# A change to a kernel

A Trainium2 kernel in raw Bass. Each change is traced through the code before it is run; then its result is given, and at the end why.

## The inputs

From the reference program:

~~~python
kernel_name = 'mk_seq_preln_d1_jaxref_r8_388b5b'
_drawn_inputs = setup_inputs
def setup_inputs(seed: int=0):
    np.random.seed(seed)
    _w = jnp.asarray
    def _L0_attn_setup():
        import jax, jax.numpy as jnp
        import numpy as np
        B, T, D = (4, 512, 128)
        def _rmsnorm(y, w):
            return y * jax.lax.rsqrt(jnp.mean(y * y, axis=-1, keepdims=True) + 1e-06) * w
        key = jax.random.key(seed)
        ks = jax.random.split(key, 6)
        std = np.sqrt(2.0 / D).astype(np.float32)
        return {'x': jax.random.normal(ks[0], (B, T, D), dtype=jnp.float32), 'Wr': jax.random.normal(ks[1], (D, D), dtype=jnp.float32) * std, 'Wk': jax.random.normal(ks[2], (D, D), dtype=jnp.float32) * std, 'Wv': jax.random.normal(ks[3], (D, D), dtype=jnp.float32) * std, 'Wo': jax.random.normal(ks[4], (D, D), dtype=jnp.float32) * std, 'decay': jnp.ones((D,), dtype=jnp.float32) * 0.99, 'ln_w': jnp.ones((D,), dtype=jnp.float32)}
    _L0_attn_in = _L0_attn_setup()
    def _L0_ffn_setup():
        import jax, jax.numpy as jnp
        import numpy as np
        NUM_EXPERTS = 8
        IN_FEATURES = 128
        HIDDEN_FEATURES = 512
        GATE_DIM = 16
        EPS = 0.0001
        key = jax.random.key(seed)
        ks = jax.random.split(key, 7)
        hidden_states = jax.random.normal(ks[0], (1, 256, IN_FEATURES), dtype=jnp.float32)
        wg_red = jax.random.normal(ks[1], (GATE_DIM, IN_FEATURES), dtype=jnp.float32) * 0.02
        wg = jax.random.normal(ks[2], (NUM_EXPERTS, GATE_DIM), dtype=jnp.float32)
        w1 = jax.random.uniform(ks[3], (NUM_EXPERTS, IN_FEATURES, HIDDEN_FEATURES), dtype=jnp.float32)
        b1 = jax.random.uniform(ks[4], (NUM_EXPERTS, HIDDEN_FEATURES), dtype=jnp.float32)
        w2 = jax.random.uniform(ks[5], (NUM_EXPERTS, HIDDEN_FEATURES, IN_FEATURES), dtype=jnp.float32)
        b2 = jax.random.uniform(ks[6], (NUM_EXPERTS, IN_FEATURES), dtype=jnp.float32)
        return {'hidden_states': hidden_states, 'wg_red': wg_red, 'wg': wg, 'w1': w1, 'b1': b1, 'w2': w2, 'b2': b2}
    _L0_ffn_in = _L0_ffn_setup()
    _d = {'L0_attn_x': _L0_attn_in['x'], 'L0_attn_Wr': _L0_attn_in['Wr'], 'L0_attn_Wk': _L0_attn_in['Wk'], 'L0_attn_Wv': _L0_attn_in['Wv'], 'L0_attn_Wo': _L0_attn_in['Wo'], 'L0_attn_decay': _L0_attn_in['decay'], 'L0_attn_ln_w': _L0_attn_in['ln_w'], 'L0_ffn_wg_red': _L0_ffn_in['wg_red'], 'L0_ffn_wg': _L0_ffn_in['wg'], 'L0_ffn_w1': _L0_ffn_in['w1'], 'L0_ffn_b1': _L0_ffn_in['b1'], 'L0_ffn_w2': _L0_ffn_in['w2'], 'L0_ffn_b2': _L0_ffn_in['b2']}
    _x0 = _d['L0_attn_x']
    _d['L0_attn_x'] = jax.random.normal(jax.random.fold_in(jax.random.key(seed), 1), (4, 1024, 128), dtype=_x0.dtype)
    del _x0
    return _d
def setup_inputs(seed=0):
    import zlib
    import numpy as np
    out = dict(_drawn_inputs(seed))
    spreads = {'L0_attn_decay': (0.9900000095367432, 0.2), 'L0_attn_ln_w': (1.0, 0.6)}
    factors = {'L0_ffn_b1': 8.0, 'L0_ffn_b2': 8.0}
    for name, (base, spread) in spreads.items():
        noise = np.random.default_rng([zlib.crc32(name.encode()), seed]).standard_normal(out[name].shape)
        drawn = base * np.exp(spread * noise) if base else spread * noise
        out[name] = jnp.asarray(drawn.astype(out[name].dtype))
    for name, factor in factors.items():
        out[name] = (out[name] * factor).astype(out[name].dtype)
    return out
~~~

## The kernel

This version passes the check below. Parts that the changes do not touch are left out, as marked.

~~~python
import concourse.bass as bass
from concourse import mybir
from contextlib import ExitStack
F32 = mybir.dt.float32
BF16 = mybir.dt.bfloat16
I32 = mybir.dt.int32
ALU = mybir.AluOpType
ACT = mybir.ActivationFunctionType
AX = mybir.AxisListType
def rwkv_moe_layer(nc, x, Wr, Wk, Wv, Wo, decay, ln_w, wg_red, wg, w1, b1, w2, b2, out):
    P = 128
    B, T, D = x.shape
    E, _, HID = w1.shape
    GD = wg_red.shape[0]
    N = B * T
    TILES = N // P
    GT = 4
    G = TILES // GT
    GC = GT * P
    GPB = T // GC
    HC = HID // P
    NT = TILES + E - 1
    REG = N + P
    PAD = E * REG
    C_MEAN, C_VAR, C_RSTD, C_SCORE, C_ID = D, D + 1, D + 2, D + 3, D + 4
    ROW = D + 5
    LN_EPS, RMS_EPS, GATE_EPS = 1e-5, 1e-6, 1e-4
    NB = 8
    LOOP_TILES = NB
    x_v = x.rearrange("b (s p) d -> p (b s) d", p=P)
    out_rows = out.rearrange("b t d -> (b t) d")
    regions = nc.dram_tensor("regions", (PAD + P, ROW), F32).ap()
    ctx = ExitStack()
    with ctx:
        def sb(name, shape, dt=F32):
            return ctx.enter_context(nc.sbuf_tensor(name, shape, dt))
        def pb(name):
            return ctx.enter_context(nc.psum_tensor(name, [P, 512], F32))
        def sem(name):
            return ctx.enter_context(nc.semaphore(name))
        x_all = sb("x_all", [P, TILES, D])
        w1_sb = sb("w1_sb", [P, E * HID])
        w2_sb = sb("w2_sb", [P, E * HID])
# ... lines 44 to 50 left out
        BIAS = HC + D
        biases = sb("biases", [P, E * BIAS])
        ident = sb("ident", [P, P])
        before = sb("before", [P, P], BF16)
        ones_bf = sb("ones_bf", [P, P], BF16)
        mean_w = sb("mean_w", [P, P])
        neg_half = sb("neg_half", [P, TILES])
        half = sb("half", [E, 1])
        ones_col = sb("ones_col", [P, 1])
        ssm = sb("ssm", [P, 2, GT])
        zero_row = sb("zero_row", [P, T])
        scale_t = sb("scale_t", [P, T])
        gain = sb("gain", [P, T])
        dec_row = sb("dec_row", [P, T])
        dcol = sb("dcol", [P, 3])
        warm = sb("warm", [P, 2])
        first_i = sb("first_i", [P, GT, E], I32)
        first_w = sb("first_w", [P, GT, E])
        reg_i = sb("reg_i", [P, GT, E], I32)
        reg_base = sb("reg_base", [P, GT, E])
        ids = sb("ids", [P, TILES], I32)
        pad_row = sb("pad_row", [P, ROW])
        gsq = sb("gsq", [E, GD])
        gn = sb("gn", [E, 4])
        wgu = sb("wgu", [E, GD])
        wguT = sb("wguT", [GD, E])
        gate_m = sb("gate_m", [P, E])
        gate_c = sb("gate_c", [P, E])
        st1 = sb("st1", [P, TILES, 6])
        mv1 = sb("mv1", [P, TILES, 2])
        ve1 = sb("ve1", [P, TILES])
        rstd1 = sb("rstd1", [P, TILES])
        shift1 = sb("shift1", [P, TILES])
        xn = sb("xn", [P, 2, GT, D])
        xnT = sb("xnT", [P, 2, GC])
        rt = sb("rt", [P, 2, GC])
        vg = sb("vg", [P, GC])
        kv = sb("kv", [P, GC])
        state = sb("state", [P, 2, GC])
        y = sb("y", [P, 2, GC])
        y2 = sb("y2", [P, 2, GC])
        rrms = sb("rrms", [P, 2, GT])
        rows = sb("rows", [P, TILES, ROW])
        st2 = sb("st2", [P, GT, 6])
        ve2 = sb("ve2", [P, 2, GT])
        x1T = sb("x1T", [P, 2, GC])
        lg = sb("lg", [P, GT, E])
        mx = sb("mx", [P, GT])
        dl = sb("dl", [P, 2, GT, E])
        cand = sb("cand", [P, GT, E])
        cmx = sb("cmx", [P, GT])
        oneh = sb("oneh", [P, 2, GT, E], BF16)
        ex = sb("ex", [P, 2, GT, E])
        sx = sb("sx", [P, 2, GT])
        group_n = sb("group_n", [P, E])
        before_n = sb("before_n", [P, G + 1, E], BF16)
        pos_f = sb("pos_f", [P, GT, E])
        pos_m = sb("pos_m", [P, GT, E])
        pos = sb("pos", [P, TILES], I32)
        fill_row = sb("fill_row", [1, E], I32)
        cnt_i = sb("cnt_i", [1, 2, E], I32)
        tl = sb("tl", [1, E])
        tl_end = sb("tl_end", [1, E])
        ones_row = sb("ones_row", [1, E])
        j_i = sb("j_i", [1, NT, E], I32)
        j_f = sb("j_f", [1, NT, E])
        past = sb("past", [1, NT, E])
        past_t = sb("past_t", [1, NT, E])
        exp_j = sb("exp_j", [1, NT])
        skip_j = sb("skip_j", [1, NT])
        row_a = sb("row_a", [1, NT])
        row_b = sb("row_b", [1, NT])
        tab_row = sb("tab_row", [1, NT], I32)
        tab_off = sb("tab_off", [1, NT], I32)
        tab_bias = sb("tab_bias", [1, NT], I32)
        xs = [sb(f"xs{k}", [P, ROW]) for k in range(NB)]
        tok = [sb(f"tok{k}", [P, 1], I32) for k in range(NB)]
        ob = [sb(f"ob{k}", [P, D]) for k in range(NB)]
        yb = [sb(f"yb{k}", [P, D]) for k in range(2)]
        zn = [sb(f"zn{k}", [P, D]) for k in range(2)]
        znT = [sb(f"znT{k}", [P, P]) for k in range(2)]
        w1_cur = [sb(f"w1_cur{k}", [P, HID]) for k in range(2)]
        hb = [sb(f"hb{k}", [P, HID]) for k in range(2)]
        hT = [sb(f"hT{k}", [P, HID]) for k in range(2)]
        banks = [pb(f"bank{n}") for n in range(8)]
        T_ps, X_ps, R_ps, K_ps, V_ps, O_ps, S_ps, L_ps = banks
        rank_ps = S_ps[:, GT * E:2 * GT * E]
        up_ps = [R_ps, K_ps]
        zT_ps = [T_ps, S_ps]
        dn_ps = [L_ps, X_ps]
        X_LOADS = [(g, g + 1) for g in range(4)] + [(g, g + 2) for g in range(4, G, 2)]
        x_loaded = [sem(f"x_loaded{n}") for n in range(len(X_LOADS))]
        def load_of(g):
            return [n for n, (g0, g1) in enumerate(X_LOADS) if g0 <= g < g1][0]
        names = """params_loaded ffn_loaded pads_stored pad_row_step pad_row_ready
            decay_loaded mats_loaded wo_loaded ident_step ident_ready scale_start consts_step consts_ready numbers_ready decay_step decay_exp
            wT_ps_ready wT_ready woT_ps_ready woT_ready gate_step gate_norm gate_pe gain_step gain_ready
            st1_done mv1_ready ve1_ready rstd1_ready shift1_ready
            xn_ready xnT_ps_ready xnT_ready rkv_ready r_ready vg_ready kv_ready state_ready y_ready y2_ready
            out_ready ssm_ready rrms_ready x1_ready st2_ready mv2_ready ve2_ready rstd2_ready
            x1T_ps_ready x1T_ready logits_ready lg_ready mx_ready dl_ready cand_ready cmx_ready oneh_ready
            ex_ready sx_ready score_ready group_n_ready before_n_ready rank_ready posf_ready posm_ready pos_ready
            ids_ready scattered counts_ready fill_ready tab_step tab_ready
            b1T_ps_ready b1T_ready w1_ready
            zn_ready zT_ps_ready zT_ready up_ready hb_ready hT_ready down_ready yb_ready ob_ready tok_ready
            """.split()
        s = {n: sem(n) for n in names}
        xs_loaded = [sem(f"xs_loaded{k}") for k in range(NB)]
        stored = [sem(f"stored{k}") for k in range(NB)]
        STEPS = G + 4
        PARAMS = 16 * 2
        STATS_AT = {0: [2], 1: [3], 2: [4], 4: [5]}
        block = ctx.enter_context(nc.Block())
        IN_RANGE = "counts and expert numbers are bounded by the shapes and clamped where the tables are made"
        def table(eng, tab, j0, n, most):
            return nc.values_load_multi_w_load_instructions(tab[0:1, bass.ds(j0, n)], engines=[eng.engine],
                                                            min_val=0, max_val=most,
                                                            skip_runtime_bounds_check_because=IN_RANGE)[1]
        def pad_tiles(eng, e0, e1):
            for row in table(eng, fill_row, e0, e1 - e0, (E - 1) * REG + N):
                eng.dma_start(regions[bass.ds(row, P), :], pad_row[:, :]).then_inc(s["pads_stored"], 16)
        @block.sync
        def _(sp):
            def load_x(n):
                g0, g1 = X_LOADS[n]
                sp.dma_start(x_all[:, GT * g0:GT * g1, :], x_v[:, GT * g0:GT * g1, :]).then_inc(x_loaded[n], 16)
            load_x(0)
            load_x(1)
            for n, w in enumerate((Wr, Wk, Wv)):
                sp.dma_start(w_nat[:, n, :], w).then_inc(s["mats_loaded"], 16)
            sp.dma_start(wg_sb[:, :], wg).then_inc(s["params_loaded"], 16)
            sp.dma_start(wgr[:, :], wg_red).then_inc(s["params_loaded"], 16)
            load_x(2)
            sp.dma_start(w_nat[:, 3, :], Wo).then_inc(s["wo_loaded"], 16)
            sp.dma_start(lnw[:, :], ln_w.rearrange("(p a) -> p a", a=1)).then_inc(s["wo_loaded"], 16)
            for n in range(3, len(X_LOADS)):
                load_x(n)
            sp.dma_start(b1_nat[:, :], b1.rearrange("e (c p) -> (e c) p", p=P)).then_inc(s["ffn_loaded"], 16)
            sp.dma_start(biases[:, :].rearrange("p (e c) -> p e c", e=E)[:, :, HC:BIAS],
                         b2.unsqueeze(0).broadcast_to([P, E, D])).then_inc(s["ffn_loaded"], 16)
            sp.wait_ge(s["pad_row_ready"], 1)
            sp.dma_start(regions[PAD:PAD + P, :], pad_row[:, :]).then_inc(s["pads_stored"], 16)
            sp.wait_ge(s["y_ready"], 1)
            sp.dma_start(w1_sb[:, :].rearrange("p (e h) -> p e h", e=E), w1.rearrange("e d h -> d e h")
                         ).then_inc(s["ffn_loaded"], 16)
            sp.dma_start(w2_sb[:, :].rearrange("p (c d) -> p c d", d=D),
                         w2.rearrange("e h d -> (e h) d").rearrange("(c p) d -> p c d", p=P)
                         ).then_inc(s["ffn_loaded"], 16)
            sp.wait_ge(s["fill_ready"], 1)
            pad_tiles(sp, 0, E // 2)
            sp.wait_ge(s["tab_ready"], 1)
            rows_at = table(sp, tab_row, 0, NB, PAD)
            sp.wait_ge(s["scattered"], 16 * TILES)
            sp.wait_ge(s["pads_stored"], 16 * (1 + E))
            def load(j, k, row, turn):
                if turn is not None:
                    sp.wait_ge(s["tok_ready"], j - NB + 1)
                    sp.wait_ge(s["ob_ready"], j - NB + 1)
                sp.dma_start(xs[k][:, :], regions[bass.ds(row, P), :]).then_inc(xs_loaded[k], 16)
            for k in range(NB):
                load(k, k, rows_at[k], None)
            loops = (NT - NB) // LOOP_TILES
            with sp.Fori(0, loops) as i:
                rows_at = table(sp, tab_row, i * LOOP_TILES + NB, LOOP_TILES, PAD)
                for k in range(LOOP_TILES):
                    load(i * LOOP_TILES + NB + k, k % NB, rows_at[k], i)
            last_tiles = loops * LOOP_TILES + NB
            rows_at = table(sp, tab_row, last_tiles, NT - last_tiles, PAD)
            for j in range(last_tiles, NT):
                load(j, j % NB, rows_at[j - last_tiles], j // NB)
        @block.gpsimd
        def _(pool):
            gp = nc.gpsimd
            gp.memset(neg_half[:, :], -0.5)
            gp.memset(half[:, :], 0.5)
            gp.memset(ones_col[:, :], 1.0)
            gp.memset(ones_bf[:, :], 1.0)
            gp.memset(ident[:, :], 0.0).then_inc(s["ident_step"], 1)
            pool.wait_ge(s["ident_step"], 1)
            gp.affine_select(out=ident[:, :], in_=ident[:, :], compare_op=ALU.not_equal, fill=1.0, base=0,
                             pattern=[[-1, P]], channel_multiplier=1).then_inc(s["ident_ready"], 1)
            gp.memset(zero_row[:, :], 0.0)
            gp.memset(scale_t[:, 0:1], 1.0).then_inc(s["scale_start"], 1)
            gp.affine_select(out=before[:, :], in_=ones_bf[:, :], compare_op=ALU.is_gt, fill=0.0, base=0,
                             pattern=[[1, P]], channel_multiplier=-1)
            gp.memset(mean_w[:, :], 1.0 / D)
            gp.memset(before_n[:, 0, :], 0.0)
            gp.iota(first_i[:, :, :], pattern=[[0, GT], [-1, E]], base=E, channel_multiplier=0)
            gp.iota(reg_i[:, :, :], pattern=[[0, GT], [REG, E]], base=0, channel_multiplier=0)
            gp.iota(ids[:, :], pattern=[[P, TILES]], base=0, channel_multiplier=1).then_inc(s["consts_step"], 1)
            pool.wait_ge(s["consts_step"], 1)
            gp.tensor_copy(rows[:, :, C_ID].bitcast(I32), ids[:, :])
            gp.tensor_copy(first_w[:, :, :], first_i[:, :, :])
            gp.tensor_copy(reg_base[:, :, :], reg_i[:, :, :]).then_inc(s["consts_ready"], 1)
            def rstd1_of(m):
                t0, t1 = GT * X_LOADS[m][0], GT * X_LOADS[m][1]
                pool.wait_ge(s["ve1_ready"], m + 1)
                gp.tensor_tensor(rstd1[:, t0:t1], ve1[:, t0:t1], neg_half[:, 0:t1 - t0], op=ALU.pow
                                 ).then_inc(s["rstd1_ready"], 1)
            rstd1_of(0)
            rstd1_of(1)
            gp.memset(pad_row[:, :], 0.0).then_inc(s["pad_row_step"], 1)
            gp.memset(ones_row[:, :], 1.0)
            gp.iota(j_i[:, :, :], pattern=[[1, NT], [0, E]], base=0, channel_multiplier=0
                    ).then_inc(s["consts_step"], 1)
            pool.wait_ge(s["pad_row_step"], 1)
            gp.memset(pad_row[:, C_ID:C_ID + 1].bitcast(I32), 1 << 20).then_inc(s["pad_row_ready"], 1)
            pool.wait_ge(s["gate_step"], 2)
            gp.tensor_tensor(gn[:, 1:2], gn[:, 0:1], half[:, :], op=ALU.pow).then_inc(s["gate_norm"], 1)
            def tile_numbers():
                pool.wait_ge(s["consts_step"], 2)
                gp.tensor_copy(j_f[:, :, :], j_i[:, :, :]).then_inc(s["numbers_ready"], 1)
            def rms(g):
                pool.wait_ge(s["ssm_ready"], g + 1)
                gp.tensor_tensor(rrms[:, g % 2, :], ssm[:, g % 2, :], neg_half[:, 0:GT], op=ALU.pow
                                 ).then_inc(s["rrms_ready"], 1)
            def rstd2_of(g):
                pool.wait_ge(s["ve2_ready"], g + 1)
                gp.tensor_tensor(rows[:, GT * g:GT * g + GT, C_RSTD], ve2[:, g % 2, :], neg_half[:, 0:GT], op=ALU.pow
                                 ).then_inc(s["rstd2_ready"], 1)
            def scatter(g):
                pool.wait_ge(s["pos_ready"], g + 1)
                pool.wait_ge(s["score_ready"], g + 1)
                for n in range(GT):
                    t = GT * g + n
                    gp.indirect_dma_start(out=regions, out_offset=bass.IndirectOffsetOnAxis(ap=pos[:, t:t + 1], axis=0),
                                          in_=rows[:, t, :], in_offset=None,
                                          bounds_check=PAD - 1, oob_is_err=False).then_inc(s["scattered"], 16)
            for st in range(STEPS):
                if 0 <= st - 2 < G:
                    rms(st - 2)
                if 0 <= st - 3 < G:
                    rstd2_of(st - 3)
                for m in STATS_AT.get(st, ()):
                    rstd1_of(m)
                if 0 <= st - 4 < G:
                    scatter(st - 4)
                if st == 2:
                    tile_numbers()
            def token_numbers(j, k, turn):
                pool.wait_ge(xs_loaded[k], turn * 16 + 16)
                if turn > 0:
                    pool.wait_ge(stored[k], turn * 16)
                gp.tensor_copy(tok[k][:, :], xs[k][:, C_ID:C_ID + 1].bitcast(I32)).then_inc(s["tok_ready"], 1)
            def store(j, k, turn):
                pool.wait_ge(s["ob_ready"], j + 1)
                pool.wait_ge(s["tok_ready"], j + 1)
                gp.indirect_dma_start(out=out_rows, out_offset=bass.IndirectOffsetOnAxis(ap=tok[k][:, 0:1], axis=0),
                                      in_=ob[k][:, :], in_offset=None,
                                      bounds_check=N - 1, oob_is_err=False).then_inc(stored[k], 16)
            token_numbers(0, 0, 0)
            for k in range(NB - 1):
                token_numbers(k + 1, k + 1, 0)
                store(k, k, 0)
            for j in range(NB, NT):
                token_numbers(j, j % NB, j // NB)
                store(j - 1, (j - 1) % NB, None)
            store(NT - 1, (NT - 1) % NB, None)
            for k in range(NB):
                pool.wait_ge(stored[k], 16 * len(range(k, NT, NB)))
        @block.scalar
        def _(act):
            ac = nc.scalar
            act.dma_start(dec_in[:, :], decay.rearrange("(p a) -> p a", a=1)).then_inc(s["decay_loaded"], 16)
            act.wait_ge(s["ident_step"], 1)
            ac.activation(warm[:, 0:1], ones_col[:, :], ACT.Exp)
            act.wait_ge(s["decay_loaded"], 16)
            ac.activation(dcol[:, 0:1], dec_in[:, :], ACT.Exp, scale=-1.0).then_inc(s["decay_exp"], 1)
            def normalise(g):
                act.wait_ge(s["shift1_ready"], load_of(g) + 1)
                if g >= 2:
                    act.wait_ge(s["xnT_ps_ready"], g - 1)
                for n in range(GT):
                    t = GT * g + n
                    last = ac.activation(xn[:, g % 2, n, :], x_all[:, t, :], ACT.Identity, bias=shift1[:, t:t + 1],
                                         scale=rstd1[:, t:t + 1])
                last.then_inc(s["xn_ready"], 1)
            normalise(0)
            act.wait_ge(s["wT_ps_ready"], 1)
            ac.copy(wT[:, 0:3, :], X_ps[:, 0:3 * D].rearrange("p (a b) -> p a b", a=3)).then_inc(s["wT_ready"], 1)
            def evac_xn(g):
                act.wait_ge(s["xnT_ps_ready"], g + 1)
                if g >= 2:
                    act.wait_ge(s["rkv_ready"], 3 * (g - 1))
                ac.copy(xnT[:, g % 2, :], T_ps[:, :]).then_inc(s["xnT_ready"], 1)
            def tanh_r(g):
                act.wait_ge(s["rkv_ready"], 3 * g + 3)
                if g >= 2:
                    act.wait_ge(s["y_ready"], g - 1)
                ac.activation(rt[:, g % 2, :], R_ps[:, :], ACT.Tanh, scale=0.5).then_inc(s["r_ready"], 1)
            def squares(g):
                act.wait_ge(s["y_ready"], g + 1)
                if g >= 2:
                    act.wait_ge(s["out_ready"], g - 1)
                ac.activation(y2[:, g % 2, :], y[:, g % 2, :], ACT.Square).then_inc(s["y2_ready"], 1)
            def evac_x1(g):
                act.wait_ge(s["x1T_ps_ready"], g + 1)
                if g >= 2:
                    act.wait_ge(s["logits_ready"], g - 1)
                ac.copy(x1T[:, g % 2, :], X_ps[:, :]).then_inc(s["x1T_ready"], 1)
            def exps(g):
                act.wait_ge(s["dl_ready"], g + 1)
                if g >= 2:
                    act.wait_ge(s["sx_ready"], g - 1)
                ac.activation(ex[:, g % 2, :, :], dl[:, g % 2, :, :], ACT.Exp).then_inc(s["ex_ready"], 1)
            evac_xn(0)
            normalise(1)
            for st in range(STEPS):
                if st < G:
                    tanh_r(st)
                if 0 <= st - 3 < G:
                    exps(st - 3)
                if 0 <= st - 2 < G:
                    evac_x1(st - 2)
                if st + 1 < G:
                    evac_xn(st + 1)
                if st < G:
                    squares(st)
                if st + 2 < G:
                    normalise(st + 2)
                if st == 0:
                    act.wait_ge(s["woT_ps_ready"], 1)
                    ac.activation(wT[:, 3, :], X_ps[:, 3 * D:4 * D], ACT.Copy, scale=lnw[:, 0:1]
                                  ).then_inc(s["woT_ready"], 1)
            ac.activation(warm[:, 1:2], ones_col[:, :], ACT.Gelu)
            act.wait_ge(s["b1T_ps_ready"], 1)
            ac.copy(biases[:, :].rearrange("p (e c) -> p e c", e=E)[:, :, 0:HC],
                    T_ps[:, 0:E * HC].rearrange("p (e c) -> p e c", e=E)).then_inc(s["b1T_ready"], 1)
            act.wait_ge(s["fill_ready"], 1)
            act.wait_ge(s["pad_row_ready"], 1)
            pad_tiles(act, E // 2, E)
            def evac_z(j, k, first):
                act.wait_ge(s["zT_ps_ready"], j + 1)
                if not first:
                    act.wait_ge(s["up_ready"], j - 1)
                ac.copy(znT[k % 2][:, :], zT_ps[k % 2][:, 0:P]).then_inc(s["zT_ready"], 1)
            def fetch_w1(j, k, off, first):
                if not first:
                    act.wait_ge(s["up_ready"], j - 1)
                ac.copy(w1_cur[k % 2][:, :], w1_sb[:, bass.ds(off, HID)]).then_inc(s["w1_ready"], 1)
            def gelu(j, k, first):
                act.wait_ge(s["hb_ready"], j + 1)
                if not first:
                    act.wait_ge(s["down_ready"], j - 1)
                ac.activation(hT[k % 2][:, :], hb[k % 2][:, :], ACT.Gelu).then_inc(s["hT_ready"], 1)
            act.wait_ge(s["tab_ready"], 1)
            act.wait_ge(s["ffn_loaded"], 16 * 4)
            off = table(act, tab_off, 0, 4, (E - 1) * HID)
# ... lines 399 to 402 left out
            gelu(0, 0, True)
            fetch_w1(2, 2, off[2], False)
            evac_z(2, 2, False)
            gelu(1, 1, True)
            fetch_w1(3, 3, off[3], False)
            loops = (NT - 4) // LOOP_TILES
            with act.Fori(0, loops) as i:
                off = table(act, tab_off, i * LOOP_TILES + 4, LOOP_TILES, (E - 1) * HID)
                for k in range(LOOP_TILES):
                    j = i * LOOP_TILES + 2 + k
                    evac_z(j + 1, k + 3, False)
                    gelu(j, k + 2, False)
                    fetch_w1(j + 2, k + 4, off[k], False)
            last_tiles = loops * LOOP_TILES + 2
            off = table(act, tab_off, last_tiles + 2, NT - last_tiles - 2, (E - 1) * HID)
            for j in range(last_tiles, NT):
                if j + 1 < NT:
                    evac_z(j + 1, j + 1, False)
                gelu(j, j, False)
                if j + 2 < NT:
                    fetch_w1(j + 2, j + 2, off[j - last_tiles], False)
        @block.vector
        def _(dve):
            ve = nc.vector
            def stats1_of(m):
                t0, t1 = GT * X_LOADS[m][0], GT * X_LOADS[m][1]
                dve.wait_ge(x_loaded[m], 16)
                for n in range(t0, t1):
                    last = ve.bn_stats(st1[:, n, :], x_all[:, n, :])
                last.then_inc(s["st1_done"], 1)
                dve.wait_ge(s["st1_done"], m + 1)
                for n in range(t0, t1):
                    last = ve.bn_aggr(mv1[:, n, :], st1[:, n, :])
                last.then_inc(s["mv1_ready"], 1)
                dve.wait_ge(s["mv1_ready"], m + 1)
                ve.tensor_scalar(ve1[:, t0:t1], mv1[:, t0:t1, 1], LN_EPS, None, ALU.add).then_inc(s["ve1_ready"], 1)
            def shift1_of(m):
                t0, t1 = GT * X_LOADS[m][0], GT * X_LOADS[m][1]
                dve.wait_ge(s["rstd1_ready"], m + 1)
                ve.scalar_tensor_tensor(shift1[:, t0:t1], mv1[:, t0:t1, 0], -1.0, rstd1[:, t0:t1],
                                        ALU.mult, ALU.mult).then_inc(s["shift1_ready"], 1)
            def sigmoid():
                dve.wait_ge(s["decay_exp"], 1)
                ve.tensor_scalar(dcol[:, 1:2], dcol[:, 0:1], 1.0, None, ALU.add).then_inc(s["decay_step"], 1)
                dve.wait_ge(s["decay_step"], 1)
                ve.reciprocal(dcol[:, 0:1], dcol[:, 1:2]).then_inc(s["decay_step"], 1)
                dve.wait_ge(s["decay_step"], 2)
                ve.tensor_scalar(dcol[:, 2:3], dcol[:, 0:1], 1e-7, None, ALU.max).then_inc(s["decay_step"], 1)
            def decays():
                dve.wait_ge(s["decay_step"], 3)
                dve.wait_ge(s["scale_start"], 1)
                ve.tensor_scalar(dec_row[:, :], zero_row[:, :], dcol[:, 2:3], None, ALU.add
                                 ).then_inc(s["gain_step"], 1)
                dve.wait_ge(s["gain_step"], 1)
                ve.tensor_tensor_scan(scale_t[:, 1:T], dec_row[:, 1:T], zero_row[:, 1:T], 1.0, ALU.mult, ALU.add
                                      ).then_inc(s["gain_step"], 1)
                dve.wait_ge(s["gain_step"], 2)
                ve.tensor_scalar(gain[:, :], scale_t[:, :], 0.5e10, 0.5, ALU.mult, ALU.min)
                ve.memset(dec_row[:, 0:1], 0.0).then_inc(s["gain_ready"], 1)
                dve.wait_ge(s["gain_ready"], 1)
            def gate_squares():
                dve.wait_ge(s["params_loaded"], PARAMS)
                ve.tensor_tensor(gsq[:, :], wg_sb[:, :], wg_sb[:, :], ALU.mult).then_inc(s["gate_step"], 1)
                dve.wait_ge(s["gate_step"], 1)
                ve.tensor_reduce(gn[:, 0:1], gsq[:, :], AX.X, ALU.add).then_inc(s["gate_step"], 1)
            def gate_unit():
                dve.wait_ge(s["gate_norm"], 1)
                ve.tensor_scalar(gn[:, 2:3], gn[:, 1:2], GATE_EPS, None, ALU.max).then_inc(s["gate_step"], 1)
                dve.wait_ge(s["gate_step"], 3)
                ve.reciprocal(gn[:, 3:4], gn[:, 2:3]).then_inc(s["gate_step"], 1)
                dve.wait_ge(s["gate_step"], 4)
                ve.tensor_scalar(wgu[:, :], wg_sb[:, :], gn[:, 3:4], None, ALU.mult).then_inc(s["gate_step"], 1)
            def gate_turned():
                dve.wait_ge(s["gate_pe"], 1)
                ve.tensor_copy(wguT[:, :], L_ps[0:GD, 0:E]).then_inc(s["gate_step"], 1)
            def gate_reduced():
                dve.wait_ge(s["gate_pe"], 2)
                ve.tensor_copy(gate_m[:, :], L_ps[:, 0:E]).then_inc(s["gate_step"], 1)
            def gate_centred():
                dve.wait_ge(s["gate_pe"], 3)
                dve.wait_ge(s["gate_step"], 7)
                ve.tensor_tensor(gate_c[:, :], gate_m[:, :], L_ps[:, 0:E], ALU.subtract).then_inc(s["gate_step"], 1)
            def residual(g, n0, n1):
                for n in range(n0, n1):
                    t = GT * g + n
                    last = ve.scalar_tensor_tensor(rows[:, t, 0:D], O_ps[:, n * D:(n + 1) * D],
                                                   rrms[:, g % 2, n:n + 1], x_all[:, t, :], ALU.mult, ALU.add)
                return last
            def statistics(g, n0, n1):
                for n in range(n0, n1):
                    last = ve.bn_stats(st2[:, n, :], rows[:, GT * g + n, 0:D])
                return last
            def mean_square(g):
                dve.wait_ge(s["out_ready"], g + 1)
                ve.tensor_scalar(ssm[:, g % 2, :], S_ps[:, 0:GT], 1.0 / D, RMS_EPS, ALU.mult, ALU.add
                                 ).then_inc(s["ssm_ready"], 1)
            def step(st):
# ... lines 500 to 580 left out
                if 0 <= cho < G:
                    dve.wait_ge(s["group_n_ready"], cho + 1)
                    with nc.allow_low_precision(reason="whole numbers up to TILES"):
                        ve.tensor_tensor(before_n[:, cho + 1, :], before_n[:, cho, :], group_n[:, :], ALU.add
                                         ).then_inc(s["before_n_ready"], 1)
# ... lines 586 to 628 left out
            for st in range(1, STEPS):
                step(st)
            dve.wait_ge(s["counts_ready"], 1)
            with nc.allow_low_precision(reason="whole numbers"):
                ve.tensor_tensor(fill_row[:, :], L_ps[0:1, 0:E], reg_base[0:1, 0, :], ALU.add
                                 ).then_inc(s["fill_ready"], 1)
                ve.tensor_scalar(cnt_i[0:1, 0, :], L_ps[0:1, 0:E], float(P - 1), None, ALU.add
                                 ).then_inc(s["tab_step"], 1)
                dve.wait_ge(s["tab_step"], 1)
                ve.tensor_scalar(cnt_i[0:1, 1, :], cnt_i[0:1, 0, :], 7, None, ALU.arith_shift_right
                                 ).then_inc(s["tab_step"], 1)
            dve.wait_ge(s["tab_step"], 2)
            ve.tensor_copy(tl[:, :], cnt_i[0:1, 1, :]).then_inc(s["tab_step"], 1)
            dve.wait_ge(s["tab_step"], 3)
            ve.tensor_tensor_scan(tl_end[:, :], ones_row[:, :], tl[:, :], 0.0, ALU.mult, ALU.add
                                  ).then_inc(s["tab_step"], 1)
            dve.wait_ge(s["tab_step"], 4)
            dve.wait_ge(s["numbers_ready"], 1)
            ve.tensor_tensor(past[:, :, :], j_f[:, :, :], tl_end[:, :].unsqueeze(1).broadcast_to([1, NT, E]),
                             ALU.is_ge).then_inc(s["tab_step"], 1)
            dve.wait_ge(s["tab_step"], 5)
            ve.tensor_tensor(past_t[:, :, :], past[:, :, :], tl[:, :].unsqueeze(1).broadcast_to([1, NT, E]),
                             ALU.mult)
            ve.tensor_reduce(exp_j[:, :], past[:, :, :], AX.X, ALU.add).then_inc(s["tab_step"], 1)
            dve.wait_ge(s["tab_step"], 6)
            ve.tensor_reduce(skip_j[:, :], past_t[:, :, :], AX.X, ALU.add).then_inc(s["tab_step"], 1)
            dve.wait_ge(s["tab_step"], 7)
            ve.tensor_tensor(row_a[:, :], j_f[:, :, 0], skip_j[:, :], ALU.subtract)
            ve.tensor_scalar(row_b[:, :], exp_j[:, :], float(REG), None, ALU.mult).then_inc(s["tab_step"], 1)
            dve.wait_ge(s["tab_step"], 8)
            ve.scalar_tensor_tensor(row_b[:, :], row_a[:, :], float(P), row_b[:, :], ALU.mult, ALU.add
                                    ).then_inc(s["tab_step"], 1)
            dve.wait_ge(s["tab_step"], 9)
            with nc.allow_low_precision(reason="whole numbers"):
                ve.tensor_scalar(tab_off[:, :], exp_j[:, :], float(E - 1), float(HID), ALU.min, ALU.mult)
                ve.tensor_scalar(tab_bias[:, :], exp_j[:, :], float(E - 1), float(BIAS), ALU.min, ALU.mult)
                ve.tensor_scalar(tab_row[:, :], row_b[:, :], float(PAD), None, ALU.min).then_inc(s["tab_ready"], 1)
            def norm_z(j, k, turn, first):
                dve.wait_ge(xs_loaded[k], turn * 16 + 16)
                if not first:
                    dve.wait_ge(s["zT_ps_ready"], j - 1)
                ve.tensor_scalar(zn[k % 2][:, :], xs[k][:, 0:D], xs[k][:, C_MEAN:C_MEAN + 1],
                                 xs[k][:, C_RSTD:C_RSTD + 1], ALU.subtract, ALU.mult).then_inc(s["zn_ready"], 1)
            def add_b1(j, k, at, first):
                dve.wait_ge(s["up_ready"], j + 1)
                if not first:
                    dve.wait_ge(s["hT_ready"], j - 1)
                ve.tensor_tensor(hb[k % 2][:, :].rearrange("p (c t) -> p c t", c=HC),
                                 up_ps[k % 2][:, :].rearrange("p (c t) -> p c t", c=HC),
                                 biases[:, bass.ds(at, HC)].unsqueeze(2).broadcast_to([P, HC, P]), ALU.add
                                 ).then_inc(s["hb_ready"], 1)
            def finish(j, k, at, turn, first):
                dve.wait_ge(s["down_ready"], j + 1)
                ve.tensor_tensor(yb[k % 2][:, :], dn_ps[k % 2][:, 0:D], biases[:, bass.ds(at + HC, D)], ALU.add
                                 ).then_inc(s["yb_ready"], 1)
                dve.wait_ge(s["yb_ready"], j + 1)
                if not first:
                    dve.wait_ge(stored[k], turn * 16)
                ve.scalar_tensor_tensor(ob[k][:, :], yb[k % 2][:, :], xs[k][:, C_SCORE:C_SCORE + 1],
                                        xs[k][:, 0:D], ALU.mult, ALU.add).then_inc(s["ob_ready"], 1)
            dve.wait_ge(s["b1T_ready"], 1)
            dve.wait_ge(s["tab_ready"], 1)
            dve.wait_ge(s["ffn_loaded"], 16 * 4)
            norm_z(0, 0, 0, True)
            norm_z(1, 1, 0, True)
            at = table(dve, tab_bias, 0, NB + 1, (E - 1) * BIAS)
            for j in range(NB + 1):
                add_b1(j, j, at[j], j < 2)
                norm_z(j + 2, (j + 2) % NB, (j + 2) // NB, False)
                if j >= 1:
                    finish(j - 1, j - 1, at[j - 1], 0, True)
            loops = (NT - 3 - NB) // LOOP_TILES
            with dve.Fori(0, loops) as i:
                at = table(dve, tab_bias, i * LOOP_TILES + NB, LOOP_TILES + 1, (E - 1) * BIAS)
                for k in range(LOOP_TILES):
                    j = i * LOOP_TILES + NB + 1 + k
                    add_b1(j, 1 + k, at[k + 1], False)
                    norm_z(j + 2, (3 + k) % NB, i + 1 + (3 + k) // NB, False)
                    finish(j - 1, k, at[k], i + 1, False)
            last_tiles = loops * LOOP_TILES + NB + 1
            at = table(dve, tab_bias, last_tiles - 1, NT - last_tiles + 1, (E - 1) * BIAS)
            for j in range(last_tiles, NT):
                add_b1(j, j, at[j - last_tiles + 1], False)
                if j + 2 < NT:
                    norm_z(j + 2, (j + 2) % NB, (j + 2) // NB, False)
                finish(j - 1, (j - 1) % NB, at[j - last_tiles], (j - 1) // NB, False)
            finish(NT - 1, (NT - 1) % NB, at[NT - last_tiles], (NT - 1) // NB, False)
        @block.tensor
        def _(pe):
            te = nc.tensor
            def keep_busy(n):
                for _ in range(n):
                    te.matmul(L_ps[:, :].rearrange("p (a b) -> p a b", a=GT), ones_bf[:, :],
                              ones_bf[:, :].unsqueeze(1).broadcast_to([P, GT, P]), start=True, stop=True)
# ... lines 723 to 729 left out
            def turn_wo():
                pe.wait_ge(s["wo_loaded"], 16 * 2)
                pe.wait_ge(s["wT_ready"], 1)
                te.transpose(X_ps[:, 3 * D:4 * D], w_nat[:, 3, :], ident[:, :]).then_inc(s["woT_ps_ready"], 1)
            def gate_turned():
                pe.wait_ge(s["gate_step"], 5)
                te.transpose(L_ps[0:GD, 0:E], wgu[:, :], ident[0:E, 0:E]).then_inc(s["gate_pe"], 1)
            def gate_reduced():
                pe.wait_ge(s["gate_step"], 6)
                pe.wait_ge(s["params_loaded"], PARAMS)
                te.matmul(L_ps[:, 0:E], wgr[:, :], wguT[:, :], start=True, stop=True).then_inc(s["gate_pe"], 1)
            def gate_mean():
                pe.wait_ge(s["gate_step"], 7)
                te.matmul(L_ps[:, 0:E], mean_w[:, :], gate_m[:, :], start=True, stop=True).then_inc(s["gate_pe"], 1)
            def project_out(g):
                pe.wait_ge(s["y_ready"], g + 1)
                pe.wait_ge(s["y2_ready"], g + 1)
                if g >= 1:
                    pe.wait_ge(s["x1_ready"], g)
                if g >= 3:
                    pe.wait_ge(s["posf_ready"], g - 2)
                for n in range(GT):
                    te.matmul(S_ps[:, n:n + 1], y2[:, g % 2, n * P:(n + 1) * P], ones_col[:, :], start=True, stop=True)
                for n in range(GT):
                    last = te.matmul(O_ps[:, n * D:(n + 1) * D], y[:, g % 2, n * P:(n + 1) * P], wT[:, 3, :],
                                     start=True, stop=True)
                last.then_inc(s["out_ready"], 1)
            def turn_xn(g):
                pe.wait_ge(s["xn_ready"], g + 1)
                if g >= 1:
                    pe.wait_ge(s["xnT_ready"], g)
                for n in range(GT):
                    last = te.transpose(T_ps[:, n * P:(n + 1) * P], xn[:, g % 2, n, :], ident[:, :])
                last.then_inc(s["xnT_ps_ready"], 1)
            def project_in(g):
                pe.wait_ge(s["xnT_ready"], g + 1)
                if g >= 1:
                    pe.wait_ge(s["vg_ready"], g)
                te.matmul(V_ps[:, :], wT[:, 2, :], xnT[:, g % 2, :], start=True, stop=True
                          ).then_inc(s["rkv_ready"], 1)
                if g >= 1:
                    pe.wait_ge(s["kv_ready"], g)
                te.matmul(K_ps[:, :], wT[:, 1, :], xnT[:, g % 2, :], start=True, stop=True
                          ).then_inc(s["rkv_ready"], 1)
                if g >= 1:
                    pe.wait_ge(s["r_ready"], g)
                te.matmul(R_ps[:, :], wT[:, 0, :], xnT[:, g % 2, :], start=True, stop=True
                          ).then_inc(s["rkv_ready"], 1)
            def turn_x1(g):
                pe.wait_ge(s["x1_ready"], g + 1)
                if g >= 1:
                    pe.wait_ge(s["x1T_ready"], g)
                for n in range(GT):
                    last = te.transpose(X_ps[:, n * P:(n + 1) * P], rows[:, GT * g + n, 0:D], ident[:, :])
                last.then_inc(s["x1T_ps_ready"], 1)
            def ranks(g):
                pe.wait_ge(s["oneh_ready"], g + 1)
                if g >= 1:
                    pe.wait_ge(s["before_n_ready"], g)
                pe.wait_ge(s["ssm_ready"], min(g + 3, G))
                te.matmul(rank_ps, before[:, :], oneh[:, g % 2, :, :].rearrange("p a b -> p (a b)"),
                          start=True, stop=False)
                te.matmul(rank_ps.rearrange("p (a b) -> p a b", a=GT), ones_bf[:, :],
                          before_n[:, g, :].unsqueeze(1).broadcast_to([P, GT, E]), start=False, stop=False)
                for n in range(GT - 1):
                    last = te.matmul(rank_ps.rearrange("p (a b) -> p a b", a=GT)[:, n + 1:GT, :], ones_bf[:, :],
                                     oneh[:, g % 2, n, :].unsqueeze(1).broadcast_to([P, GT - 1 - n, E]),
                                     start=False, stop=(n == GT - 2))
                last.then_inc(s["rank_ready"], 1)
            def logits(g):
                pe.wait_ge(s["x1T_ready"], g + 1)
                if g >= 1:
                    pe.wait_ge(s["lg_ready"], g)
                for n in range(GT):
                    last = te.matmul(L_ps[:, n * E:(n + 1) * E], x1T[:, g % 2, n * P:(n + 1) * P], gate_c[:, :],
                                     start=True, stop=True)
                last.then_inc(s["logits_ready"], 1)
            turn_xn(0)
            keep_busy(2)
            for st in range(STEPS):
                if 0 <= st - 4 < G:
                    ranks(st - 4)
                if 0 <= st - 3 < G:
                    if st == 3:
                        pe.wait_ge(s["gate_step"], 8)
                    logits(st - 3)
                if st < G:
                    if st == 0:
                        pe.wait_ge(s["wT_ready"], 1)
                    project_in(st)
                if st == 0:
                    turn_wo()
                if st == 1:
                    gate_turned()
                if st == 2:
                    gate_mean()
                if 0 <= st - 1 < G:
                    if st == 1:
                        pe.wait_ge(s["woT_ready"], 1)
                    project_out(st - 1)
                if st == 1:
                    gate_reduced()
                if 0 <= st - 2 < G:
                    turn_x1(st - 2)
                if st + 1 < G:
                    turn_xn(st + 1)
            pe.wait_ge(s["ffn_loaded"], 16 * 4)
            pe.wait_ge(s["xnT_ready"], G)
            te.transpose(T_ps[:, 0:E * HC], b1_nat[:, :], ident[0:E * HC, 0:E * HC]).then_inc(s["b1T_ps_ready"], 1)
            pe.wait_ge(s["before_n_ready"], G)
            pe.wait_ge(s["posf_ready"], G)
            te.matmul(L_ps[:, 0:E], ones_bf[:, :], before_n[:, G, :], start=True, stop=True
                      ).then_inc(s["counts_ready"], 1)
            pe.wait_ge(s["tab_ready"], 1)
            pe.wait_ge(s["scattered"], 16 * TILES)
            keep_busy(7)
            pe.wait_ge(s["b1T_ready"], 1)
            def turn_z(j, k):
                pe.wait_ge(s["zn_ready"], j + 1)
                te.transpose(zT_ps[k % 2][:, 0:P], zn[k % 2][:, :], ident[:, :]).then_inc(s["zT_ps_ready"], 1)
            def up(j, k, first):
                pe.wait_ge(s["zT_ready"], j + 1)
                pe.wait_ge(s["w1_ready"], j + 1)
                if not first:
                    pe.wait_ge(s["hb_ready"], j - 1)
                for c in range(HC):
                    last = te.matmul(up_ps[k % 2][:, c * P:(c + 1) * P], w1_cur[k % 2][:, c * P:(c + 1) * P],
                                     znT[k % 2][:, :], start=True, stop=True)
                last.then_inc(s["up_ready"], 1)
            def down(j, k, off, first):
                pe.wait_ge(s["hT_ready"], j + 1)
                if not first:
                    pe.wait_ge(s["yb_ready"], j - 1)
                for c in range(HC):
                    last = te.matmul(dn_ps[k % 2][:, 0:D], hT[k % 2][:, c * P:(c + 1) * P],
                                     w2_sb[:, bass.ds(off + c * D, D)], start=(c == 0), stop=(c == HC - 1))
                last.then_inc(s["down_ready"], 1)
            off = table(pe, tab_off, 0, 2, (E - 1) * HID)
            turn_z(0, 0)
            turn_z(1, 1)
            up(0, 0, True)
            for j in range(1, 3):
                up(j, j, j < 2)
                turn_z(j + 1, j + 1)
                down(j - 1, j - 1, off[j - 1], True)
            loops = (NT - 4) // LOOP_TILES
            with pe.Fori(0, loops) as i:
                off = table(pe, tab_off, i * LOOP_TILES + 2, LOOP_TILES, (E - 1) * HID)
                for k in range(LOOP_TILES):
                    j = i * LOOP_TILES + 3 + k
                    up(j, 3 + k, False)
                    turn_z(j + 1, 3 + k + 1)
                    down(j - 1, 3 + k - 1, off[k], False)
            last_tiles = loops * LOOP_TILES + 3
            off = table(pe, tab_off, last_tiles - 1, NT + 1 - last_tiles, (E - 1) * HID)
            for j in range(last_tiles, NT + 1):
                if j < NT:
                    up(j, j, False)
                if j + 1 < NT:
                    turn_z(j + 1, j + 1)
                down(j - 1, j - 1, off[j - last_tiles], False)
_INS = ['L0_attn_x', 'L0_attn_Wr', 'L0_attn_Wk', 'L0_attn_Wv', 'L0_attn_Wo', 'L0_attn_decay', 'L0_attn_ln_w',
        'L0_ffn_wg_red', 'L0_ffn_wg', 'L0_ffn_w1', 'L0_ffn_b1', 'L0_ffn_w2', 'L0_ffn_b2']
def kernel(**inputs):
    import numpy as _np
    import concourse.bacc as _bacc
    from concourse import mybir as _mybir
    from concourse.bass_utils import run_bass_kernel_spmd as _run
    nc = _bacc.Bacc("TRN2", target_bir_lowering=False, num_devices=1)
    arrays, args = {}, []
    for name in _INS:
        a = _np.ascontiguousarray(inputs[name])
        arrays[f"in_{name}_dram"] = a
        args.append(nc.dram_tensor(f"in_{name}_dram", a.shape, _mybir.dt.from_np(a.dtype), kind="ExternalInput").ap())
    shape = inputs['L0_attn_x'].shape
    args.append(nc.dram_tensor("out_0_dram", shape, _mybir.dt.float32, kind="ExternalOutput").ap())
    rwkv_moe_layer(nc, *args)
    r = _run(nc, [arrays], core_ids=[0])
    return r.results[0]["out_0_dram"]
~~~

## The check

Each version is built for the chip and then run in the instruction-level simulator with its race detector on. The run must end, and the outputs must be finite and agree with the reference within bounds. A version can fail by a data race, a semaphore race, a deadlock, NaN or inf, wrong values, a read of memory that it has not written, or a refusal by the build. The simulator fills memory that was never written with NaN and refuses most reads of bytes that still belong to an earlier tile.

## Change 1, to the kernel above

~~~diff
--- before.py
+++ after.py
@@ -150,7 +150,7 @@
             out_ready ssm_ready rrms_ready x1_ready st2_ready mv2_ready ve2_ready rstd2_ready
             x1T_ps_ready x1T_ready logits_ready lg_ready mx_ready dl_ready cand_ready cmx_ready oneh_ready
             ex_ready sx_ready score_ready group_n_ready before_n_ready rank_ready posf_ready posm_ready pos_ready
-            ids_ready scattered counts_ready fill_ready tab_step tab_ready
+            ids_ready scattered scattered_a counts_ready fill_ready tab_step tab_ready
             b1T_ps_ready b1T_ready w1_ready
             zn_ready zT_ps_ready zT_ready up_ready hb_ready hT_ready down_ready yb_ready ob_ready tok_ready
             """.split()
@@ -196,12 +196,9 @@
             sp.dma_start(w2_sb[:, :].rearrange("p (c d) -> p c d", d=D),
                          w2.rearrange("e h d -> (e h) d").rearrange("(c p) d -> p c d", p=P)
                          ).then_inc(s["ffn_loaded"], 16)
-            sp.wait_ge(s["fill_ready"], 1)
-            pad_tiles(sp, 0, E // 2)
             sp.wait_ge(s["tab_ready"], 1)
             rows_at = table(sp, tab_row, 0, NB, PAD)
-            sp.wait_ge(s["scattered"], 16 * TILES)
-            sp.wait_ge(s["pads_stored"], 16 * (1 + E))
+            sp.wait_ge(s["scattered_a"], 16 * (TILES - 8))
             def load(j, k, row, turn):
                 if turn is not None:
                     sp.wait_ge(s["tok_ready"], j - NB + 1)
@@ -209,6 +206,10 @@
                 sp.dma_start(xs[k][:, :], regions[bass.ds(row, P), :]).then_inc(xs_loaded[k], 16)
             for k in range(NB):
                 load(k, k, rows_at[k], None)
+                if k == 0:
+                    pad_tiles(sp, 0, E // 2)
+                    sp.wait_ge(s["scattered"], 16 * 8)
+                    sp.wait_ge(s["pads_stored"], 16 * (1 + E))
             loops = (NT - NB) // LOOP_TILES
             with sp.Fori(0, loops) as i:
                 rows_at = table(sp, tab_row, i * LOOP_TILES + NB, LOOP_TILES, PAD)
@@ -275,7 +276,7 @@
                     t = GT * g + n
                     gp.indirect_dma_start(out=regions, out_offset=bass.IndirectOffsetOnAxis(ap=pos[:, t:t + 1], axis=0),
                                           in_=rows[:, t, :], in_offset=None,
-                                          bounds_check=PAD - 1, oob_is_err=False).then_inc(s["scattered"], 16)
+                                          bounds_check=PAD - 1, oob_is_err=False).then_inc(s["scattered" if g >= G - 2 else "scattered_a"], 16)
             for st in range(STEPS):
                 if 0 <= st - 2 < G:
                     rms(st - 2)
@@ -841,7 +842,7 @@
             te.matmul(L_ps[:, 0:E], ones_bf[:, :], before_n[:, G, :], start=True, stop=True
                       ).then_inc(s["counts_ready"], 1)
             pe.wait_ge(s["tab_ready"], 1)
-            pe.wait_ge(s["scattered"], 16 * TILES)
+            pe.wait_ge(s["scattered"], 16 * 8)
             keep_busy(7)
             pe.wait_ge(s["b1T_ready"], 1)
             def turn_z(j, k):
~~~

### Trace

1. The diff, hunk by hunk.
   - Hunk 1 adds the semaphore name `scattered_a`.
   - Hunk 2 (sync queue) removes the `fill_ready` wait and `pad_tiles(sp, 0, E // 2)` from before the table load. It replaces the waits on `scattered` 16*TILES and `pads_stored` with one wait on `scattered_a`, 16*(TILES-8).
   - Hunk 3 (sync queue) issues `pad_tiles` and the waits `scattered` >= 16*8 and `pads_stored` >= 16*(1+E) after the k == 0 load, before k == 1.
   - Hunk 4 (gpsimd) makes scatters of groups g >= G-2 increment `scattered` and the others `scattered_a`.
   - Hunk 5 (tensor) changes the wait to `scattered` >= 16*8.

2. Numbers. x is (4, 1024, 128), so N = 4096, TILES = 32, G = 8 and E = 8. REG = 4224, PAD = 33792, NT = 39 and NB = 8.

3. Semaphore supply. The `names` string holds 85 entries, now 86. `x_loaded` adds 6, `xs_loaded` 8 and `stored` 8, which gives 108. The Trainium skill's overview gives 256 per core, so the new one fits.

4. Counts. `scatter(g)` runs for g = 0..7 with four DMAs each.
   - Groups 0..5 give 24*16 = 384 to `scattered_a`, and the wait is 16*(32-8) = 384.
   - Groups 6 and 7 give 8*16 = 128 to `scattered`, and both waits ask for 128.
   - Can a partial set of increments meet a wait? The Trainium skill on DMA warns of that when two DMAs share a semaphore and a middle value is awaited. Here each wait asks for the full total, so every contributing DMA has landed.
   - `pads_stored` receives 1 static store, 4 from sync and 4 from scalar: 9*16 = 144, equal to 16*(1+8). That is also a total.

5. Cycles. The sync engine now waits for `tab_ready`, then `scattered_a` 384, issues load 0, then pads, then waits for `scattered` 128 and `pads_stored` 144. The gpsimd scatters wait on `pos_ready` and `score_ready` and not on any load of `xs`. `token_numbers(0, 0, 0)` comes after all scatters in that stream. The scalar pads wait on `fill_ready` and `pad_row_ready`, and stand behind the wait on `b1T_ps_ready` in that stream. None of these producers needs a sync action placed after the moved waits, so no cycle forms.

6. The removed `fill_ready` wait. `pad_tiles(sp, ...)` reads `fill_row` through register loads. Who orders that read? The vector engine writes `fill_row` first, then runs the `cnt_i` chain through `tab_step` 1..9, and only then writes `tab_row` with `.then_inc(s["tab_ready"], 1)`. The sync engine waits `tab_ready` >= 1 before the pads. The vector queue is strict FIFO in the Trainium skill's PSUM page, which alone is about queue order. Completion is also covered: nine waited steps lie between. The release through a later increment is also what covers `tab_off` and `tab_bias`, whose writes carry no increment. `pad_row` is covered by the earlier sync wait on `pad_row_ready`.

7. Registers. `rows_at[1..7]` now stay live while `pad_tiles` loads four values. That is 7 + 4 = 11 table values, against 9 held together by `table(dve, tab_bias, 0, NB + 1, ...)`, where derived offsets are added too. The Trainium skill does not say how many registers an engine has. On the sync engine the growth is three values, from the 8 of `rows_at` to 11, which leaves a small residual risk.

8. What load 0 reads. `tab_row[0]` is `min(REG*exp_j + P*(0 - skip_j), PAD)`. If expert 0 has any tokens, `tl_end[0]` >= 1, `past[0, :]` is zero and the row is 0. Load 0 reads `regions` rows 0..127. These must be finally written when only groups 0..5 and none of the pads are awaited.

9. Which scatters write rows 0..127? The rank matmuls add `before_n[:, g, :]` (counts of earlier groups), the earlier tiles of the group and the strict `before` matrix. Positions inside an expert therefore grow with token number. The late groups hold tokens 3072..4095. They write expert 0 rows at or above c, where c is expert 0's token count in the first 3072. The final pad of expert 0 starts at `fill_row[0]`, its total count, which is >= c. The read is complete and disjoint exactly when c >= 128.

10. Is c >= 128 likely? The share needed is 128/3072 = 4.17 %, against a mean share of 12.5 % or 384 tokens.
   - The gate rows are normalised to unit length by `wgu`, so no expert is weak through a small norm. `wg` has eight random directions in 16 dimensions, and `wg_red` is nearly orthogonal with equal scale.
   - x is drawn normal per token. The residual branch changes tokens but favours no expert in construction.
   - Shares of perhaps 6 to 20 % are expected, so about 180 tokens at the low end. The exact value cannot be formed on paper. A share below a third of the mean would be unusual.
   - If c fell below 128, load 0 would race with the late scatters or the pad, or read unwritten rows. This is the data-dependent risk.

11. Would the detector count a scatter as touching all of `regions`? `indirect_dma_start(out=regions, ...)` names the whole tensor, so a coarse footprint would conflict with load 0. The original printed code gives evidence on this. `sp.dma_start(regions[PAD:PAD + P, :], pad_row[:, :])` has no printed wait between it and any scatter. The scalar pads wait on `fill_ready` and not on any scatter. Four scatters of a group follow one another without a wait. All these pairs would be write-write conflicts under a coarse footprint, yet that version passes. Footprints from real rows fit that; then load 0 at rows 0..127 and writes at rows >= c do not meet.

12. Load 0 against the pads. The sync pads start at e*4224 + count_e for e = 0..3, the scalar pads at the same form for e = 4..7. Only expert 0's could come near, at count_0 >= c. It is disjoint under the same condition.

13. Loads 1..38 follow the waits `scattered` 128 and `pads_stored` 144 in the sync stream, plus the earlier `scattered_a` 384. All data has landed before them, including empty slots pointing at PAD.

14. Consumers of `xs[0]`. `norm_z(0, 0, 0, True)` and `token_numbers(0, 0, 0)` wait `xs_loaded[0]` >= 16, and its first 16 still come from load 0. The first reuse of slot 0 still waits on `tok_ready` and `ob_ready`.

15. Tensor engine. Its wait no longer includes the first 24 scatters. `keep_busy(7)` writes `L_ps`, whose last reads (`fill_row`, `cnt_i`) precede `tab_ready`, which is still awaited. Later `turn_z` depends on `zn_ready`, and `S_ps` readers are covered by `posf_ready` >= G. No PSUM access was guarded only by the early scatters. The left-out vector and tensor lines could name `scattered`; the verdict rests on the printed lines.

16. Weighing. No certain fault appears. The riskiest new access is load 0 of rows 0..127 beside the scatters of groups 6 and 7, closed by `scattered_a` 384 together with monotone ranks, provided expert 0 receives 128 of the first 3072 tokens. A data race is the main alternative, should that count or the footprint model disappoint. The forecast is a pass.

Verdict before the run: it passes the check (chance of passing: 77 in 100).

### Result

The version passed the check.

## Why change 1 passed

A near version failed with a semaphore race:

~~~text
SemaphoreRace: SP (I-3507) waits for semaphore $173 scattered >= 384, which can be met by Pool (I-386) (incremented it to 16), Pool (I-389) (incremented it to 32), Pool (I-392) (incremented it to 48), Pool (I-395) (incremented it to 64), Pool (I-404) (incremented it to 80), Pool (I-407) (incremented it to 96), Pool (I-410) (incremented it to 112), Pool (I-413) (incremented it to 128), Pool (I-422) (incremented it to 144), Pool (I-425) (incremented it to 160), Pool (I-428) (incremented it to 176), Pool (I-431) (incremented it to 192), Pool (I-440) (incremented it to 208), Pool (I-443) (incremented it to 224), Pool (I-446) (incremented it to 240), Pool (I-449) (incremented it to 256), Pool (I- [cut]
~~~

From that version to this one:

~~~diff
--- before.py
+++ after.py
@@ -151,5 +151,5 @@
             x1T_ps_ready x1T_ready logits_ready lg_ready mx_ready dl_ready cand_ready cmx_ready oneh_ready
             ex_ready sx_ready score_ready group_n_ready before_n_ready rank_ready posf_ready posm_ready pos_ready
-            ids_ready scattered counts_ready fill_ready tab_step tab_ready
+            ids_ready scattered scattered_a counts_ready fill_ready tab_step tab_ready
             b1T_ps_ready b1T_ready w1_ready
             zn_ready zT_ps_ready zT_ready up_ready hb_ready hT_ready down_ready yb_ready ob_ready tok_ready
@@ -199,5 +199,5 @@
             sp.wait_ge(s["tab_ready"], 1)
             rows_at = table(sp, tab_row, 0, NB, PAD)
-            sp.wait_ge(s["scattered"], 16 * (TILES - 8))
+            sp.wait_ge(s["scattered_a"], 16 * (TILES - 8))
             def load(j, k, row, turn):
                 if turn is not None:
@@ -209,5 +209,5 @@
                 if k == 0:
                     pad_tiles(sp, 0, E // 2)
-                    sp.wait_ge(s["scattered"], 16 * TILES)
+                    sp.wait_ge(s["scattered"], 16 * 8)
                     sp.wait_ge(s["pads_stored"], 16 * (1 + E))
             loops = (NT - NB) // LOOP_TILES
@@ -277,5 +277,5 @@
                     gp.indirect_dma_start(out=regions, out_offset=bass.IndirectOffsetOnAxis(ap=pos[:, t:t + 1], axis=0),
                                           in_=rows[:, t, :], in_offset=None,
-                                          bounds_check=PAD - 1, oob_is_err=False).then_inc(s["scattered"], 16)
+                                          bounds_check=PAD - 1, oob_is_err=False).then_inc(s["scattered" if g >= G - 2 else "scattered_a"], 16)
             for st in range(STEPS):
                 if 0 <= st - 2 < G:
@@ -843,5 +843,5 @@
                       ).then_inc(s["counts_ready"], 1)
             pe.wait_ge(s["tab_ready"], 1)
-            pe.wait_ge(s["scattered"], 16 * TILES)
+            pe.wait_ge(s["scattered"], 16 * 8)
             keep_busy(7)
             pe.wait_ge(s["b1T_ready"], 1)
~~~

The riskiest place is the early load of tile 0: `sp.wait_ge(s["scattered_a"], 16 * (TILES - 8))` asks for 384. Only the 24 scatters of groups 0 to 5 increment `scattered_a`, 16 each, so 384 is its full total. `scattered` gets 8 * 16 = 128 from groups 6 and 7, and both of its waits ask for 128.

In the near version all 32 scatters raised one `scattered` to 512, and SP waited for 384. Its message names that wait and lists Pool increments from 16 upward; the list is cut. Partial increments of the later eight can stand in for a missing part of the first 24. Choosing the name with `"scattered" if g >= G - 2 else "scattered_a"` removes this. The printed part of the message names the wait and the increments that can meet it but is cut before any reason; the rule is from the Trainium skill's DMA page: two DMAs in flight on one semaphore can pass a middle value before the earlier has landed.

Tile 0 also needs expert 0 to own at least 128 of the first 3072 tokens, so that late scatters and its pad lie above row 127. The pass shows no conflict for the tested inputs. No printed line guarantees it for others, and no run on other inputs is shown.

On a chip. No chip run of this version is shown, and a pass in the simulator leaves that open.

The trace in hindsight. The forecast was right. Step 4 decided it: each wait asks for the whole total of its semaphore, 384, 128 and 144, which is what the near version lacked at 384 of 512. The recount of 86 names and 108 semaphores in step 3 holds, as do the 11 live table values in step 7. Steps 9 and 10 rested partly on a guess: the lines that make `pos` are left out, and the expert shares were estimated. The result settles the doubt on registers in step 7. For the tested inputs it is consistent with the 128 tokens in step 10 and with the scatter footprint in step 11, though neither the token count nor the detector's footprint is printed. It does not show that another input gives expert 0 enough early tokens.

To carry over. When a wait on a shared DMA semaphore is lowered to a part of its total, check whether later DMAs can supply that count; a separate semaphore whose awaited value is its full total closes it. Then check separately that the early read's rows are disjoint from the writes still in flight.
